# A change to a kernel

A Trainium2 kernel in raw Bass. Each change is traced through the code before it is run; then its result is given, and at the end why.

## The inputs

The reference program's inputs, by name, type and shape:

~~~text
x: float32 [4, 256, 128]
ctx_1024: float32 [4, 512, 128]
g_xattn: float32 [1]
g_ffn: float32 [1]
L0_xattn_ln_g: float32 [128]
L0_xattn_ln_b: float32 [128]
L0_xattn_cln_g: float32 [128]
L0_xattn_cln_b: float32 [128]
L0_xattn_Wq: float32 [128, 1024]
L0_xattn_Wkv: float32 [128, 128]
L0_xattn_Wo: float32 [1024, 128]
L0_xattn_Wff1: float32 [128, 1024]
L0_xattn_Wff2: float32 [512, 128]
L0_ffn_gate_w: float32 [8, 128]
L0_ffn_correction_bias: float32 [8]
L0_ffn_Wg: float32 [8, 128, 64]
L0_ffn_Wu: float32 [8, 128, 64]
L0_ffn_Wd: float32 [8, 64, 128]
L0_ffn_Wg_s: float32 [128, 64]
L0_ffn_Wu_s: float32 [128, 64]
L0_ffn_Wd_s: float32 [64, 128]
~~~

## The kernel

This version passes the check below.

~~~python
from contextlib import ExitStack
import concourse.bass as bass
from concourse import mybir
P = 128
F32 = mybir.dt.float32
F16 = mybir.dt.float16
ALU = mybir.AluOpType
ACT = mybir.ActivationFunctionType
AX_X = mybir.AxisListType.X
def flamingo_gated_moe(nc, x, ctx_in, g_xattn, g_ffn, ln_g, ln_b, cln_g, cln_b, Wq, Wkv, Wo, Wff1, Wff2,
                       gate_wT, cbias, Wg, Wu, Wd, Wg_s, Wu_s, Wd_s, out):
    B, N, DIM = x.shape
    J = ctx_in.shape[1]
    INNER = Wq.shape[1]
    DH = Wkv.shape[1] // 2
    H = INNER // DH
    FF = Wff2.shape[0]
    E, _, I = Wg.shape
    NG, TKG, TOPK, ROUTE_SCALE = 4, 2, 4, 2.5
    EPG = E // NG
    assert DIM == P and 2 * DH == P and 2 * I == P and J % P == 0 and N % P == 0
    EPS = 1e-5
    SM_SCALE = DH ** -0.5
    SHIFT = 16.0
    TOK = B * N
    XT = TOK // P
    CT = B * J // P
    IT = N // P
    JT = J // P
    HP = H // 2
    FT = FF // P
    EP = E // 2
    CH = 512
    VW = 2 * DH + 1
    MB = 3
    OW = DH + 1
    UNITS = B * HP
    CHUNKS = 2 * UNITS
    PSLOTS = 6
    LAG = 2
    LEAD = 3
    QLEAD = LEAD + 2
    GP = 2
    GROUPS = HP // GP
    with ExitStack() as stack:
        def sb(name, shape, dt=F32):
            return stack.enter_context(nc.sbuf_tensor(name, shape, dt))
        def sem(name):
            return stack.enter_context(nc.semaphore(name))
        psM = stack.enter_context(nc.psum_tensor("psM", [P, MB, 512], F32))
        psS = stack.enter_context(nc.psum_tensor("psS", [P, 4, 512], F32))
        psO = stack.enter_context(nc.psum_tensor("psO", [P, 512], F32))
        banks = [psM[:, i, :] for i in range(MB)] + [psS[:, i, :] for i in range(4)] + [psO[:, :]]
        xs = sb("xs", [P, XT, DIM])
        yx = sb("yx", [P, XT, DIM])
        cs = sb("cs", [P, CT, DIM])
        stats = sb("stats", [P, XT + CT, 6])
        mv = sb("mv", [P, XT + CT, 2])
        vare = sb("vare", [P, XT + CT])
        std = sb("std", [P, XT + CT])
        rstd = sb("rstd", [P, XT + CT])
        xnT = sb("xnT", [P, TOK])
        cnT = sb("cnT", [P, B * J])
        wq = sb("wq", [P, INNER])
        wkk = sb("wkk", [P, 2 * DH])
        wv = sb("wv", [P, DH])
        wo = sb("wo", [P, HP, DIM])
        wf1 = sb("wf1", [P, 2 * FF])
        wf2 = sb("wf2", [P, FT, DIM])
        wg = sb("wg", [P, E, I])
        wu = sb("wu", [P, E, I])
        wd = sb("wd", [P, EP, DIM])
        wgs = sb("wgs", [P, I])
        wus = sb("wus", [P, I])
        wds = sb("wds", [I, DIM])
        gw = sb("gw", [P, E])
        cb = sb("cb", [P, E])
        lnp = sb("lnp", [P, 4])
        gates = sb("gates", [P, 2])
        tg = sb("tg", [P, 2])
        ident = sb("ident", [P, P])
        ident16 = sb("ident16", [P, P], F16)
        lower = sb("lower", [P, E, E])
        esel = sb("esel", [2 * E, EP, 2, I], F16)
        qa = sb("qa", [P, 2, H, N], F16)
        qb = sb("qb", [DH + 1, 2, H, N], F16)
        ka = sb("ka", [P, B * J], F16)
        kb = sb("kb", [DH + 1, B * J], F16)
        vm = sb("vm", [P, CT, VW], F16)
        mx = sb("mx", [P, B, IT, H])
        c16 = sb("c16", [P, B, IT, H], F16)
        cT = sb("cT", [2 * GP, 2, GROUPS, N], F16)
        p32 = sb("p32", [P, 4, 2 * CH])
        ph = sb("ph", [P, PSLOTS, 2 * CH], F16)
        pl = sb("pl", [P, PSLOTS, 2 * CH], F16)
        rden = sb("rden", [P, 2, 2, IT])
        on = sb("on", [P, 2, IT, H, DH])
        oT = sb("oT", [P, HP, 2, N])
        act_g = sb("act_g", [P, 2, N])
        act_u = sb("act_u", [P, 2, N])
        ffT = sb("ffT", [P, FT, TOK])
        hS = sb("hS", [I, TOK])
        cmpA = sb("cmpA", [P, IT, E, E])
        cmpB = sb("cmpB", [P, IT, E, E])
        es = sb("es", [P, IT, E])
        sc = sb("sc", [P, IT, E])
        scc = sb("scc", [P, IT, E])
        grp = sb("grp", [P, IT, NG])
        gsel = sb("gsel", [P, IT, NG])
        choice = sb("choice", [P, IT, E])
        rank = sb("rank", [P, IT, E])
        grank = sb("grank", [P, IT, NG])
        wsum = sb("wsum", [P, IT])
        cw = sb("cw", [P, IT, E])
        cw16 = sb("cw16", [P, IT, 2 * E], F16)
        cwT = sb("cwT", [2 * E, 2, N], F16)
        x1 = xs
        y2T = xnT
        outt = cs
        ld_x = [sem(f"ld_x{b}") for b in range(B)]
        ld_c = [sem(f"ld_c{b}") for b in range(B)]
        ld_p = sem("ld_p")
        ld_k, ld_q = sem("ld_k"), sem("ld_q")
        ld_f, ld_o, ld_m = sem("ld_f"), sem("ld_o"), sem("ld_m")
        consts = sem("consts")
        chain = sem("chain")
        tg_ready = sem("tg_ready")
        idents = sem("idents")
        var_ready = [sem(f"var{b}_ready") for b in range(B)]
        std_ready = [sem(f"std{b}_ready") for b in range(B)]
        rs_ready = [sem(f"rs{b}_ready") for b in range(B)]
        zx_ready = [sem(f"zx{b}_ready") for b in range(B)]
        zc_ready = [sem(f"zc{b}_ready") for b in range(B)]
        ready = [sem(f"bank{k}_ready") for k in range(8)]
        xnT_ready, cnT_ready = sem("xnT_ready"), sem("cnT_ready")
        ka_ready, kb_ready = sem("ka_ready"), sem("kb_ready")
        vh_ready, vl_ready = sem("vh_ready"), sem("vl_ready")
        qh_ready, ql_ready = sem("qh_ready"), sem("ql_ready")
        qb_ready = [[sem(f"qb{s}_{g}_ready") for g in range(GROUPS)] for s in range(2)]
        crow_ready = [[sem(f"crow{s}_{g}_ready") for g in range(GROUPS)] for s in range(2)]
        mx_ready = sem("mx_ready")
        c16_ready, cT_ready = sem("c16_ready"), sem("cT_ready")
        s_ready = sem("s_ready")
        ph_ready = sem("ph_ready")
        p32_ready = sem("p32_ready")
        pl_dve, pl_pool = sem("pl_dve"), sem("pl_pool")
        o_ready, on_ready = sem("o_ready"), sem("on_ready")
        oT_ready = sem("oT_ready")
        th_ready = sem("th_ready")
        gated = sem("gated")
        scaled = sem("scaled")
        x1_ready = sem("x1_ready")
        y_var_ready, y_std_ready = sem("y_var_ready"), sem("y_std_ready")
        y2_ready, y2T_ready = sem("y2_ready"), sem("y2T_ready")
        es_ready, cw_ready, cwT_ready = sem("es_ready"), sem("cw_ready"), sem("cwT_ready")
        out_ready, stored = sem("out_ready"), sem("stored")
        tasks, bank_of, order = [], [], []
        phase = []
        def task(*t):
            order.append(("task", len(tasks)))
            bank_of.append(len(tasks) % (MB if now == 1 else 8))
            tasks.append(t)
            phase.append(now)
        def maxima(u):
            b, hp = u // HP, u % HP
            return [("M", b, 2 * hp + h, it) for h in range(2) for it in range(IT)] if u < UNITS else []
        def emit(*ts):
            for t in ts:
                if t[0] in ("STAT", "ROOT", "NORM", "NEG", "ST", "SQ", "RTA", "RTB", "RTC"):
                    order.append(t)
                else:
                    task(*t)
        now = 0
        emit(("STAT", 0), ("ROOT", 0), ("NORM", 0), ("XT", 0), ("CT", 0), ("STAT", 1), ("K", 0), ("Q", 0, 0), ("Q", 0, 1),
             ("ROOT", 1), ("NORM", 1), *maxima(0), ("Q", 0, 2), *maxima(1), ("NEG", 0, 0), ("STAT", 2), ("C", 0, 0),
             ("STAT", 3), ("V", 0), ("ROOT", 2), ("ROOT", 3), ("Q", 0, 3), ("Q", 0, 4), *maxima(2), ("XT", 1), ("CT", 1))
        now = 1
        side = [[] for _ in range(UNITS + LAG)]
        def at(u, *ts):
            side[u].extend(ts)
        for b in range(1, B):
            at(HP * (b - 1), ("K", b))
            at(HP * (b - 1) + 1, ("V", b))
        at(1, ("NORM", 2))
        at(4, ("XT", 2))
        at(5, ("CT", 2))
        at(6, ("NORM", 3))
        at(10, ("XT", 3))
        at(11, ("CT", 3))
        for b, u in ((0, 1), (1, 5), (2, 10), (3, 18)):
            for ft in range(FT):
                at(u + ft, ("F", b, ft))
        for b in range(B - 1):
            s = HP * (b + 1) + LAG
            at(s, ("T", b, 0, 0), ("T", b, 0, 1))
            at(s + 1, ("T", b, 1, 0), ("T", b, 1, 1))
            if b < B - 2:
                at(s + 2, ("W", IT * b))
                at(s + 3, ("W", IT * b + 1))
                at(s + 4, ("ST", b))
                at(s + 5, ("SQ", b), ("YT", b))
                at(s + 6, ("L", b), ("E", b, 0))
                at(s + 7, ("RTA", b), ("E", b, 1))
                at(s + 8, ("RTB", b), ("E", b, 2))
                at(s + 9, ("RTC", b), ("E", b, 3))
                at(s + 10, ("CWT", b), ("E", b, 4))
                at(s + 11, ("CB", b, 0), ("CB", b, 1))
                at(s + 12, ("D", IT * b))
                at(s + 13, ("D", IT * b + 1))
            else:
                at(s + 1, ("W", IT * b))
                at(s + 2, ("W", IT * b + 1), ("ST", b))
                at(s + 3, ("SQ", b), ("YT", b))
                at(s + 4, ("L", b), ("E", b, 0))
                at(s + 5, ("RTA", b), ("E", b, 1))
                at(s + 6, ("RTB", b), ("E", b, 2))
                at(s + 7, ("RTC", b), ("E", b, 3))
        for u in range(UNITS + LAG):
            ms = maxima(u + LEAD)
            if u < UNITS:
                order.append(("S", u, 0))
            if u % GP == GP - 1 and u + GP < UNITS:
                emit(("C", (u + GP) // HP, (u + GP) % HP // GP))
            emit(*ms[:2])
            if 1 <= u <= UNITS:
                order.append(("PL", 2 * u - 1))
            if u >= LAG:
                order.append(("PV", u - LAG, 0))
            if u < UNITS:
                order.append(("S", u, 1))
            emit(*ms[2:])
            if ms and (u + LEAD) % GP == GP - 1:
                emit(("NEG", (u + LEAD) // HP, (u + LEAD) % HP // GP))
            if u >= LAG:
                order.append(("PV", u - LAG, 1))
                order.append(("O", u - LAG))
            if u + QLEAD < UNITS:
                emit(("Q", (u + QLEAD) // HP, (u + QLEAD) % HP))
            emit(*side[u])
        now = 2
        b, c = B - 1, B - 2
        emit(("T", b, 0, 0), ("T", b, 0, 1), ("T", b, 1, 0), ("T", b, 1, 1), ("W", IT * b), ("W", IT * b + 1), ("ST", b),
             ("CWT", c), ("E", c, 4), ("SQ", b), ("CB", c, 0), ("CB", c, 1), ("YT", b), ("L", b), ("RTA", b),
             ("E", b, 0), ("E", b, 1), ("RTB", b), ("RTC", b), ("E", b, 2), ("E", b, 3), ("E", b, 4), ("D", IT * c), ("D", IT * c + 1),
             ("CWT", b), ("CB", b, 0), ("CB", b, 1), ("D", IT * b), ("D", IT * b + 1))
        def before(n, kinds):
            return sum(1 for t in tasks[:n] if t[0] in kinds)
        def stands(n):
            return ready[bank_of[n]], sum(1 for m in range(n + 1) if bank_of[m] == bank_of[n])
        def read_out(n):
            t = tasks[n]
            same = before(n, (t[0],)) + 1
            return {"XT": xnT_ready, "CT": cnT_ready, "K": kb_ready, "V": vl_ready, "Q": ql_ready, "M": mx_ready,
                    "C": cT_ready, "T": oT_ready, "W": x1_ready, "YT": y2T_ready, "L": es_ready, "F": gated,
                    "E": gated, "CB": scaled, "CWT": cwT_ready, "D": out_ready}[t[0]], \
                (nth(n) if t[0] in ("F", "E") else same)
        def nth(n):
            return before(n, ("F", "E")) + 1
        def gated_by(*t):
            return nth(tasks.index(t))
        def scaled_by(c, p):
            return before(tasks.index(("CB", c, p // 2)), ("CB",)) + 1
        pooled = {n for n in range(CHUNKS) if n % 8 != 3}
        def wait_split(eng, n):
            if n in pooled:
                eng.wait_ge(pl_pool, sum(1 for m in pooled if m <= n))
            else:
                eng.wait_ge(pl_dve, n + 1 - sum(1 for m in pooled if m <= n))
        block = stack.enter_context(nc.Block())
        c_t = ctx_in.rearrange("b (t p) d -> p (b t) d", p=P)
        @block.sync
        def _(sp):
            x_t = x.rearrange("b (t p) d -> p (b t) d", p=P)
            for b in range(B):
                sp.dma_start(xs[:, IT * b:IT * (b + 1), :], x_t[:, IT * b:IT * (b + 1), :]).then_inc(ld_x[b], 16)
                if b > 0:
                    sp.dma_start(cs[:, JT * b:JT * (b + 1), :], c_t[:, JT * b:JT * (b + 1), :]).then_inc(ld_c[b], 16)
                if b == 0:
                    sp.dma_start(wkk[:, 0:DH], Wkv[:, 0:DH]).then_inc(ld_k, 16)
                    sp.dma_start(wkk[:, DH:2 * DH], Wkv[:, 0:DH]).then_inc(ld_k, 16)
                    sp.dma_start(wv[:, :], Wkv[:, DH:2 * DH]).then_inc(ld_k, 16)
                    sp.dma_start(wq[:, :], Wq).then_inc(ld_q, 16)
            sp.dma_start(wf1[:, :], Wff1).then_inc(ld_f, 16)
            for b in range(B):
                for g in range(GROUPS):
                    hs = slice(2 * GP * g, 2 * GP * (g + 1))
                    sp.wait_ge(ql_ready, HP * b + GP * (g + 1))
                    if b >= 2:
                        sp.wait_ge(s_ready, 2 * (HP * (b - 2) + GP * (g + 1)))
                    sp.dma_start(qb[0:DH, b % 2, hs, :], qa[0:DH, b % 2, hs, :]).then_inc(qb_ready[b % 2][g], 16)
                    sp.wait_ge(cT_ready, GROUPS * b + g + 1)
                    sp.dma_start(qb[DH:DH + 1, b % 2, hs, :], cT[:, b % 2, g, :]).then_inc(crow_ready[b % 2][g], 16)
                    if b == 0 and g == 1:
                        sp.dma_start(wo[:, :, :], Wo.rearrange("(p r) d -> r p d", r=P)).then_inc(ld_o, 16)
                        sp.dma_start(wf2[:, :, :], Wff2.rearrange("(p r) d -> r p d", r=P)).then_inc(ld_o, 16)
                        sp.dma_start(wg[:, :, :], Wg.rearrange("e h i -> h e i")).then_inc(ld_m, 16)
                        sp.dma_start(wu[:, :, :], Wu.rearrange("e h i -> h e i")).then_inc(ld_m, 16)
                        sp.dma_start(wd[:, :, :], Wd.rearrange("(p e) i d -> (e i) p d", e=2)).then_inc(ld_m, 16)
                        sp.dma_start(wgs[:, :], Wg_s).then_inc(ld_m, 16)
                        sp.dma_start(wus[:, :], Wu_s).then_inc(ld_m, 16)
                        sp.dma_start(wds[:, :], Wd_s).then_inc(ld_m, 16)
                        sp.dma_start(gw[:, :], gate_wT).then_inc(ld_m, 16)
                        sp.dma_start(cb[:, :], cbias.rearrange("(a e) -> a e", a=1).broadcast_to([P, E])).then_inc(ld_m, 16)
            o_t = out.rearrange("b (t p) d -> p (b t) d", p=P)
            for t in range(XT):
                sp.wait_ge(out_ready, t + 1)
                sp.dma_start(o_t[:, t, :], outt[:, t, :]).then_inc(stored, 16)
            sp.wait_ge(stored, 16 * XT)
        @block.gpsimd
        def _(pool):
            nc.gpsimd.memset(ident[:, :], 0.0).then_inc(idents, 1)
            nc.gpsimd.memset(ident16[:, :], 0.0).then_inc(idents, 1)
            pool.wait_ge(idents, 2)
            for m in (ident, ident16):
                nc.gpsimd.affine_select(out=m[:, :], in_=m[:, :], compare_op=ALU.not_equal, fill=1.0, base=0,
                                        pattern=[[-1, P]], channel_multiplier=1).then_inc(idents, 1)
            nc.gpsimd.memset(lower[:, :, :], 0.0).then_inc(consts, 1)
            nc.gpsimd.memset(esel[:, :, :, :], 0.0).then_inc(consts, 1)
            nc.gpsimd.memset(vm[:, :, DH:DH + 1], 1.0).then_inc(consts, 1)
            pool.wait_ge(idents, 4)
            pool.wait_ge(consts, 3)
            nc.gpsimd.memset(kb[DH:DH + 1, :], SHIFT).then_inc(consts, 1)
            pool.wait_ge(consts, 4)
            nc.gpsimd.affine_select(out=lower[:, :, :], in_=lower[:, :, :], compare_op=ALU.is_ge, fill=1.0, base=0,
                                    pattern=[[-1, E], [1, E]], channel_multiplier=0).then_inc(consts, 1)
            nc.gpsimd.affine_select(out=esel[:, :, :, :], in_=esel[:, :, :, :], compare_op=ALU.not_equal, fill=1.0,
                                    base=0, pattern=[[-2, EP], [-1, 2], [0, I]], channel_multiplier=1).then_inc(consts, 1)
            pool.wait_ge(consts, 6)
            nc.gpsimd.affine_select(out=esel[:, :, :, :], in_=esel[:, :, :, :], compare_op=ALU.not_equal, fill=1.0,
                                    base=-E, pattern=[[-2, EP], [-1, 2], [0, I]], channel_multiplier=1).then_inc(consts, 1)
            for item in order:
                if item[0] == "NORM" and item[1] > 0:
                    b = item[1]
                    pool.wait_ge(rs_ready[b], 1)
                    for i in range(IT * b, IT * (b + 1)):
                        last = nc.gpsimd.tensor_scalar(yx[:, i, :], xs[:, i, :], mv[:, i, 0:1], rstd[:, i:i + 1],
                                                       ALU.subtract, ALU.mult)
                    last.then_inc(zx_ready[b], 1)
                    for i in range(JT * b, JT * (b + 1)):
                        last = nc.gpsimd.tensor_scalar(cs[:, i, :], cs[:, i, :], mv[:, XT + i, 0:1],
                                                       rstd[:, XT + i:XT + i + 1], ALU.subtract, ALU.mult)
                    last.then_inc(zc_ready[b], 1)
                elif item[0] == "S":
                    n = 2 * item[1] + item[2]
                    if n in pooled:
                        if n >= PSLOTS:
                            pool.wait_ge(o_ready, item[1] - 2)
                        pool.wait_ge(ph_ready, n + 1)
                        nc.gpsimd.tensor_tensor(pl[:, n % PSLOTS, :], p32[:, n % 4, :], ph[:, n % PSLOTS, :],
                                                ALU.subtract).then_inc(pl_pool, 1)
        @block.tensor
        def _(pe):
            def mm(o, l, r, start=True, stop=True):
                return nc.tensor.matmul(o, l, r, start=start, stop=stop)
            pe.wait_ge(idents, 4)
            for item in order:
                if item[0] == "S":
                    _, u, jp = item
                    n, b, hp = 2 * u + jp, u // HP, u % HP
                    if hp % GP == 0 and jp == 0:
                        pe.wait_ge(qb_ready[b % 2][hp // GP], 16 * (b // 2 + 1))
                        pe.wait_ge(crow_ready[b % 2][hp // GP], 16 * (b // 2 + 1))
                        pe.wait_ge(kb_ready, b + 1)
                    if n == 0:
                        pe.wait_ge(consts, 7)
                    if n < 2:
                        for k in range(MB + 2 * n, MB + 2 * n + 2):
                            first = [m for m in range(len(tasks)) if bank_of[m] == k and phase[m] == 0]
                            pe.wait_ge(*read_out(first[-1]))
                    else:
                        pe.wait_ge(ph_ready, n - 1)
                    for j in range(2):
                        k0 = b * J + (2 * jp + j) * P
                        o = psS[:, 2 * (n % 2) + j, :]
                        mm(o, ka[:, k0:k0 + P], qa[:, b % 2, 2 * hp:2 * hp + 2, :], stop=False)
                        last = mm(o, kb[:, k0:k0 + P], qb[:, b % 2, 2 * hp:2 * hp + 2, :], start=False)
                    last.then_inc(s_ready, 1)
                elif item[0] == "PV":
                    _, u, h = item
                    b = u // HP
                    if h == 0:
                        wait_split(pe, 2 * u)
                        wait_split(pe, 2 * u + 1)
                        pe.wait_ge(ph_ready, 2 * u + 2)
                        pe.wait_ge(vl_ready, b + 1)
                        if u >= 1:
                            pe.wait_ge(on_ready, u)
                        else:
                            first = [m for m in range(len(tasks)) if bank_of[m] == MB + 4 and phase[m] == 0]
                            pe.wait_ge(*read_out(first[-1]))
                    for it in range(IT):
                        g = (h * IT + it) * OW
                        o = psO[:, g:g + OW]
                        for jt in range(JT):
                            n = (2 * u + jt // 2) % PSLOTS
                            c0 = (jt % 2) * CH + h * N + it * P
                            v = vm[:, JT * b + jt, :]
                            mm(o, ph[:, n, c0:c0 + P], v[:, 0:OW], start=(jt == 0), stop=False)
                            mm(o[:, 0:DH], ph[:, n, c0:c0 + P], v[:, OW:VW], start=False, stop=False)
                            last = mm(o, pl[:, n, c0:c0 + P], v[:, 0:OW], start=False, stop=(jt == JT - 1))
                    if h == 1:
                        last.then_inc(o_ready, 1)
                elif item[0] == "task":
                    n = item[1]
                    t, k = tasks[n], bank_of[n]
                    o, b, c = banks[k], t[1], t[1]
                    earlier = [m for m in range(n) if bank_of[m] == k]
                    if k < MB or (earlier and phase[earlier[-1]] == phase[n]):
                        if earlier:
                            pe.wait_ge(*read_out(earlier[-1]))
                    elif k < MB + 4 and phase[n] == 2:
                        pe.wait_ge(ph_ready, CHUNKS)
                    elif phase[n] == 2:
                        pe.wait_ge(on_ready, UNITS)
                    if t[0] == "XT":
                        pe.wait_ge(zx_ready[b], 1)
                        for i in range(IT):
                            last = nc.tensor.transpose(o[:, i * P:(i + 1) * P], yx[:, IT * b + i, :], ident[:, :])
                    elif t[0] == "CT":
                        pe.wait_ge(zc_ready[b], 1)
                        for i in range(JT):
                            last = nc.tensor.transpose(o[:, i * P:(i + 1) * P], cs[:, JT * b + i, :], ident[:, :])
                    elif t[0] == "K":
                        if b == 0:
                            pe.wait_ge(ld_k, 48)
                        pe.wait_ge(cnT_ready, b + 1)
                        last = mm(o, wkk[:, :], cnT[:, b * J:(b + 1) * J])
                    elif t[0] == "V":
                        pe.wait_ge(cnT_ready, b + 1)
                        for i in range(JT):
                            k0 = b * J + i * P
                            last = mm(o[:, i * DH:(i + 1) * DH], cnT[:, k0:k0 + P], wv[:, :])
                    elif t[0] == "Q":
                        if b == 0:
                            pe.wait_ge(ld_q, 16)
                        pe.wait_ge(xnT_ready, b + 1)
                        last = mm(o[:, 0:N], wq[:, t[2] * P:(t[2] + 1) * P], xnT[:, b * N:(b + 1) * N])
                    elif t[0] == "M":
                        _, _, h, it = t
                        pe.wait_ge(ka_ready, b + 1)
                        pe.wait_ge(ql_ready, HP * b + h // 2 + 1)
                        last = mm(o, qa[:, b % 2, h, it * P:(it + 1) * P], ka[:, b * J:(b + 1) * J])
                    elif t[0] == "C":
                        g = t[2]
                        hs = slice(2 * GP * g, 2 * GP * (g + 1))
                        pe.wait_ge(c16_ready, GROUPS * b + g + 1)
                        o16 = o.bitcast(F16)
                        for it in range(IT):
                            last = nc.tensor.transpose(o16[0:2 * GP, it * P:(it + 1) * P], c16[:, b, it, hs], ident16[:, :])
                    elif t[0] == "F":
                        ft = t[2]
                        pe.wait_ge(ld_f, 16)
                        pe.wait_ge(xnT_ready, b + 1)
                        rhs = xnT[:, b * N:(b + 1) * N]
                        mm(o[:, 0:N], wf1[:, FF + ft * P:FF + (ft + 1) * P], rhs)
                        last = mm(o[:, N:2 * N], wf1[:, ft * P:(ft + 1) * P], rhs)
                    elif t[0] == "T":
                        _, _, it, half = t
                        pe.wait_ge(on_ready, HP * (b + 1))
                        for i in range(4):
                            hp = 4 * half + i
                            last = nc.tensor.transpose(
                                o[:, i * P:(i + 1) * P],
                                on[:, b % 2, it, 2 * hp:2 * hp + 2, :].rearrange("p h d -> p (h d)"), ident[:, :])
                    elif t[0] == "W":
                        tt = t[1]
                        pe.wait_ge(gated, gated_by("F", tt // IT, FT - 1))
                        pe.wait_ge(ld_o, 32)
                        tc = slice(tt * P, (tt + 1) * P)
                        for ft in range(FT):
                            mm(o[:, 0:DIM], ffT[:, ft, tc], wf2[:, ft, :], start=(ft == 0), stop=False)
                        pe.wait_ge(oT_ready, 2 * (tt + 1))
                        for hp in range(HP):
                            last = mm(o[:, 0:DIM], oT[:, hp, tt // IT % 2, (tt % IT) * P:(tt % IT + 1) * P], wo[:, hp, :],
                                      start=False, stop=(hp == HP - 1))
                    elif t[0] == "YT":
                        pe.wait_ge(y2_ready, c + 1)
                        for i in range(IT):
                            last = nc.tensor.transpose(o[:, i * P:(i + 1) * P], yx[:, IT * c + i, :], ident[:, :])
                    elif t[0] == "L":
                        pe.wait_ge(ld_m, 128)
                        pe.wait_ge(y2T_ready, c + 1)
                        for i in range(IT):
                            t0 = c * N + i * P
                            last = mm(o[:, i * E:(i + 1) * E], y2T[:, t0:t0 + P], gw[:, :])
                    elif t[0] == "E":
                        p, rows, rhs = t[2], P if t[2] < EP else I, y2T[:, c * N:(c + 1) * N]
                        for half, (we, ws) in enumerate(((wg, wgs), (wu, wus))):
                            w = we[:, 2 * p:2 * p + 2, :].rearrange("h e i -> h (e i)") if p < EP else ws[:, :]
                            last = mm(o[0:rows, half * N:(half + 1) * N], w, rhs)
                    elif t[0] == "CWT":
                        pe.wait_ge(cw_ready, c + 1)
                        o16 = o.bitcast(F16)
                        for i in range(IT):
                            last = nc.tensor.transpose(o16[0:2 * E, i * P:(i + 1) * P], cw16[:, i, :], ident16[:, :])
                    elif t[0] == "CB":
                        pe.wait_ge(cwT_ready, c + 1)
                        for i in range(2):
                            last = mm(o[:, i * N:(i + 1) * N], esel[:, 2 * t[2] + i, :, :].rearrange("k e i -> k (e i)"),
                                      cwT[:, c % 2, :])
                    elif t[0] == "D":
                        tt = t[1]
                        tc = slice(tt * P, (tt + 1) * P)
                        pe.wait_ge(gated, gated_by("E", tt // IT, EP))
                        mm(o[:, 0:DIM], hS[:, tc], wds[:, :], stop=False)
                        for p in range(EP):
                            pe.wait_ge(scaled, scaled_by(tt // IT, p))
                            last = mm(o[:, 0:DIM], ffT[:, p, tc], wd[:, p, :], start=False, stop=(p == EP - 1))
                    last.then_inc(ready[k], 1)
        @block.scalar
        def _(act):
            act.dma_start(cs[:, 0:JT, :], c_t[:, 0:JT, :]).then_inc(ld_c[0], 16)
            act.dma_start(lnp[:, 0:1], ln_g.rearrange("(d a) -> d a", a=1)).then_inc(ld_p, 16)
            act.dma_start(lnp[:, 1:2], ln_b.rearrange("(d a) -> d a", a=1)).then_inc(ld_p, 16)
            act.dma_start(lnp[:, 2:3], cln_g.rearrange("(d a) -> d a", a=1)).then_inc(ld_p, 16)
            act.dma_start(lnp[:, 3:4], cln_b.rearrange("(d a) -> d a", a=1)).then_inc(ld_p, 16)
            act.dma_start(gates[:, 0:1], g_xattn.rearrange("(a e) -> a e", a=1).broadcast_to([P, 1])).then_inc(ld_p, 16)
            act.dma_start(gates[:, 1:2], g_ffn.rearrange("(a e) -> a e", a=1).broadcast_to([P, 1])).then_inc(ld_p, 16)
            def sqrt_of(sl):
                return nc.scalar.activation(std[:, sl], vare[:, sl], ACT.Sqrt)
            for item in order:
                if item[0] == "ROOT":
                    b = item[1]
                    act.wait_ge(var_ready[b], 1)
                    sqrt_of(slice(XT + JT * b, XT + JT * (b + 1)))
                    sqrt_of(slice(IT * b, IT * (b + 1))).then_inc(std_ready[b], 1)
                    if b == 0:
                        act.wait_ge(ld_p, 96)
                    if b == B - 1:
                        nc.scalar.activation(tg[:, :], gates[:, :], ACT.Tanh).then_inc(tg_ready, 1)
                elif item[0] == "SQ":
                    c = item[1]
                    act.wait_ge(y_var_ready, c + 1)
                    sqrt_of(slice(IT * c, IT * (c + 1))).then_inc(y_std_ready, 1)
                elif item[0] == "S":
                    _, u, jp = item
                    n = 2 * u + jp
                    act.wait_ge(s_ready, n + 1)
                    if n >= 4:
                        wait_split(act, n - 4)
                    if n >= PSLOTS:
                        act.wait_ge(o_ready, u - 2)
                    src = psS[:, 2 * (n % 2):2 * (n % 2) + 2, :]
                    nc.scalar.activation(p32[:, n % 4, :].rearrange("p (j c) -> p j c", j=2), src, ACT.Exp,
                                         scale=SM_SCALE).then_inc(p32_ready, 1)
                    nc.scalar.activation(ph[:, n % PSLOTS, :].rearrange("p (j c) -> p j c", j=2), src, ACT.Exp,
                                         scale=SM_SCALE).then_inc(ph_ready, 1)
                elif item[0] == "task":
                    n = item[1]
                    t = tasks[n]
                    o, b, c = banks[bank_of[n]], t[1], t[1]
                    if t[0] == "CT":
                        act.wait_ge(*stands(n))
                        nc.scalar.activation(cnT[:, b * J:(b + 1) * J], o, ACT.Identity, bias=lnp[:, 3:4],
                                             scale=lnp[:, 2:3]).then_inc(cnT_ready, 1)
                    elif t[0] == "K":
                        act.wait_ge(*stands(n))
                        nc.scalar.activation(ka[:, b * J:(b + 1) * J], o, ACT.Copy).then_inc(ka_ready, 1)
                    elif t[0] == "V":
                        act.wait_ge(*stands(n))
                        nc.scalar.activation(vm[:, JT * b:JT * (b + 1), 0:DH],
                                             o[:, 0:JT * DH].rearrange("p (t d) -> p t d", d=DH),
                                             ACT.Copy).then_inc(vh_ready, 1)
                    elif t[0] == "Q":
                        p, s = t[2], b % 2
                        if b >= 2 and p % GP == 0:
                            act.wait_ge(qb_ready[s][p // GP], 16 * (b // 2))
                        act.wait_ge(*stands(n))
                        nc.scalar.activation(qa[0:DH, s, 2 * p, :], o[0:DH, 0:N], ACT.Copy)
                        nc.scalar.activation(qa[0:DH, s, 2 * p + 1, :], o[DH:P, 0:N], ACT.Copy).then_inc(qh_ready, 1)
                    elif t[0] in ("F", "E"):
                        act.wait_ge(*stands(n))
                        g, rows = nth(n), (I if t[0] == "E" and t[2] == EP else P)
                        if g > 2:
                            act.wait_ge(gated, g - 2)
                        nc.scalar.activation(act_g[0:rows, g % 2, :], o[0:rows, 0:N], ACT.Tanh, scale=0.5).then_inc(th_ready, 1)
                    elif t[0] == "T":
                        _, _, it, half = t
                        act.wait_ge(*stands(n))
                        if b >= 2:
                            act.wait_ge(x1_ready, IT * (b - 1))
                        nc.scalar.activation(oT[:, 4 * half:4 * half + 4, b % 2, it * P:(it + 1) * P],
                                             o.rearrange("p (h c) -> p h c", h=4), ACT.Copy).then_inc(oT_ready, 1)
                    elif t[0] == "L":
                        act.wait_ge(*stands(n))
                        if c >= 1:
                            act.wait_ge(cw_ready, c)
                        nc.scalar.activation(es[:, :, :], o[:, 0:IT * E].rearrange("p (t e) -> p t e", e=E), ACT.Exp,
                                             scale=-1.0).then_inc(es_ready, 1)
                    elif t[0] == "CWT":
                        act.wait_ge(*stands(n))
                        if c >= 2:
                            act.wait_ge(scaled, scaled_by(c - 2, EP - 1))
                        nc.scalar.activation(cwT[:, c % 2, :], o.bitcast(F16)[0:2 * E, 0:N], ACT.Copy).then_inc(cwT_ready, 1)
        @block.vector
        def _(dve):
            done = [0]
            def step(ins):
                done[0] += 1
                ins.then_inc(chain, 1)
                dve.wait_ge(chain, done[0])
            def statistics(tiles):
                for i, src in tiles:
                    last = nc.vector.bn_stats(stats[:, i, :], src)
                step(last)
                for i, _ in tiles:
                    last = nc.vector.bn_aggr(mv[:, i, :], stats[:, i, :])
                step(last)
            def plus_eps(sl):
                return nc.vector.tensor_scalar(vare[:, sl], mv[:, sl, 1], EPS, None, ALU.add)
            def inverse(sl):
                return nc.vector.reciprocal(rstd[:, sl], std[:, sl])
            def normalise(dst, src, i):
                return nc.vector.tensor_scalar(dst, src, mv[:, i, 0:1], rstd[:, i:i + 1], ALU.subtract, ALU.mult)
            pair = [P, IT, E, E]
            def route_groups(c):
                gpair = [P, IT, NG, NG]
                dve.wait_ge(es_ready, c + 1)
                step(nc.vector.tensor_scalar(es[:, :, :], es[:, :, :], 1.0, None, ALU.add))
                step(nc.vector.reciprocal(sc[:, :, :], es[:, :, :]))
                step(nc.vector.tensor_tensor(scc[:, :, :], sc[:, :, :],
                                             cb[:, :].unsqueeze(1).broadcast_to([P, IT, E]), ALU.add))
                step(nc.vector.tensor_reduce(grp[:, :, :], scc[:, :, :].rearrange("p t (g m) -> p t g m", m=EPG),
                                             AX_X, ALU.add))
                other, own = grp[:, :, :].unsqueeze(2).broadcast_to(gpair), grp[:, :, :].unsqueeze(3).broadcast_to(gpair)
                a, bb = cmpA[:, :, 0:NG, 0:NG], cmpB[:, :, 0:NG, 0:NG]
                nc.vector.tensor_tensor(a, other, own, ALU.is_gt)
                step(nc.vector.tensor_tensor(bb, other, own, ALU.is_equal))
                step(nc.vector.tensor_tensor(bb, bb, lower[:, 0:NG, 0:NG].unsqueeze(1).broadcast_to(gpair), ALU.mult))
                step(nc.vector.tensor_tensor(a, a, bb, ALU.add))
                step(nc.vector.tensor_reduce(grank[:, :, :], a, AX_X, ALU.add))
                step(nc.vector.tensor_scalar(gsel[:, :, :], grank[:, :, :], float(TKG), None, ALU.is_lt))
                step(nc.vector.tensor_tensor(choice[:, :, :].rearrange("p t (g m) -> p t g m", m=EPG),
                                             scc[:, :, :].rearrange("p t (g m) -> p t g m", m=EPG),
                                             gsel[:, :, :].unsqueeze(3).broadcast_to([P, IT, NG, EPG]), ALU.mult))
            def route_ranks(c):
                other, own = choice[:, :, :].unsqueeze(2).broadcast_to(pair), choice[:, :, :].unsqueeze(3).broadcast_to(pair)
                nc.vector.tensor_tensor(cmpA[:, :, :, :], other, own, ALU.is_gt)
                step(nc.vector.tensor_tensor(cmpB[:, :, :, :], other, own, ALU.is_equal))
                step(nc.vector.tensor_tensor(cmpB[:, :, :, :], cmpB[:, :, :, :],
                                             lower[:, :, :].unsqueeze(1).broadcast_to(pair), ALU.mult))
                step(nc.vector.tensor_tensor(cmpA[:, :, :, :], cmpA[:, :, :, :], cmpB[:, :, :, :], ALU.add))
                step(nc.vector.tensor_reduce(rank[:, :, :], cmpA[:, :, :, :], AX_X, ALU.add))
                step(nc.vector.tensor_scalar(rank[:, :, :], rank[:, :, :], float(TOPK), None, ALU.is_lt))
            def route_weights(c):
                step(nc.vector.tensor_tensor(sc[:, :, :], sc[:, :, :], rank[:, :, :], ALU.mult))
                step(nc.vector.tensor_reduce(wsum[:, :], sc[:, :, :], AX_X, ALU.add))
                step(nc.vector.tensor_scalar(wsum[:, :], wsum[:, :], 1e-20, None, ALU.add))
                step(nc.vector.reciprocal(wsum[:, :], wsum[:, :]))
                step(nc.vector.tensor_scalar(wsum[:, :], wsum[:, :], ROUTE_SCALE, None, ALU.mult))
                step(nc.vector.tensor_tensor(cw[:, :, :], sc[:, :, :], wsum[:, :].unsqueeze(2).broadcast_to([P, IT, E]),
                                             ALU.mult))
                if c >= 1:
                    dve.wait_ge(cwT_ready, c)
                step(nc.vector.tensor_copy(cw16[:, :, 0:E], cw[:, :, :]))
                nc.vector.tensor_tensor(cw16[:, :, E:2 * E], cw[:, :, :], cw16[:, :, 0:E],
                                        ALU.subtract).then_inc(cw_ready, 1)
            for item in order:
                if item[0] == "STAT":
                    b = item[1]
                    dve.wait_ge(ld_x[b], 16)
                    dve.wait_ge(ld_c[b], 16)
                    xt, ct = range(IT * b, IT * (b + 1)), range(JT * b, JT * (b + 1))
                    statistics([(i, xs[:, i, :]) for i in xt] + [(XT + i, cs[:, i, :]) for i in ct])
                    plus_eps(slice(XT + JT * b, XT + JT * (b + 1)))
                    sl = slice(IT * b, IT * (b + 1))
                    nc.vector.tensor_scalar(vare[:, sl], mv[:, sl, 1], 1.0 + EPS, EPS * EPS, ALU.mult,
                                            ALU.add).then_inc(var_ready[b], 1)
                elif item[0] == "ROOT":
                    b = item[1]
                    dve.wait_ge(std_ready[b], 1)
                    inverse(slice(XT + JT * b, XT + JT * (b + 1)))
                    last = inverse(slice(IT * b, IT * (b + 1)))
                    if b > 0:
                        last.then_inc(rs_ready[b], 1)
                    else:
                        step(last)
                elif item[0] == "NORM" and item[1] == 0:
                    for i in range(IT):
                        last = normalise(yx[:, i, :], xs[:, i, :], i)
                    last.then_inc(zx_ready[0], 1)
                    for i in range(JT):
                        last = normalise(cs[:, i, :], cs[:, i, :], XT + i)
                    last.then_inc(zc_ready[0], 1)
                    dve.wait_ge(ld_p, 96)
                elif item[0] == "NEG":
                    _, b, g = item
                    hs = slice(2 * GP * g, 2 * GP * (g + 1))
                    dve.wait_ge(mx_ready, 2 * GP * IT * (GROUPS * b + g + 1))
                    nc.vector.tensor_scalar(c16[:, b, :, hs], mx[:, b, :, hs], -1.0 / SHIFT, None,
                                            ALU.mult).then_inc(c16_ready, 1)
                elif item[0] == "ST":
                    c = item[1]
                    dve.wait_ge(x1_ready, IT * (c + 1))
                    statistics([(i, x1[:, i, :]) for i in range(IT * c, IT * (c + 1))])
                    plus_eps(slice(IT * c, IT * (c + 1))).then_inc(y_var_ready, 1)
                elif item[0] == "SQ":
                    c = item[1]
                    dve.wait_ge(y_std_ready, c + 1)
                    step(inverse(slice(IT * c, IT * (c + 1))))
                    for i in range(IT * c, IT * (c + 1)):
                        last = normalise(yx[:, i, :], x1[:, i, :], i)
                    last.then_inc(y2_ready, 1)
                elif item[0] == "RTA":
                    route_groups(item[1])
                elif item[0] == "RTB":
                    route_ranks(item[1])
                elif item[0] == "RTC":
                    route_weights(item[1])
                elif item[0] == "PL":
                    n = item[1]
                    if n not in pooled:
                        if n >= PSLOTS:
                            dve.wait_ge(o_ready, n // 2 - 2)
                        dve.wait_ge(ph_ready, n + 1)
                        nc.vector.tensor_tensor(pl[:, n % PSLOTS, :], p32[:, n % 4, :], ph[:, n % PSLOTS, :],
                                                ALU.subtract).then_inc(pl_dve, 1)
                elif item[0] == "O":
                    u = item[1]
                    b, hp = u // HP, u % HP
                    dve.wait_ge(o_ready, u + 1)
                    if b >= 2 and hp == 0:
                        dve.wait_ge(oT_ready, 4 * (b - 1))
                    o = psO[:, 0:2 * IT * OW].rearrange("p (h t w) -> p h t w", h=2, w=OW)
                    step(nc.vector.reciprocal(rden[:, u % 2, :, :], o[:, :, :, DH]))
                    nc.vector.tensor_tensor(
                        on[:, b % 2, :, 2 * hp:2 * hp + 2, :].rearrange("p t h d -> p h t d"), o[:, :, :, 0:DH],
                        rden[:, u % 2, :, :].unsqueeze(3).broadcast_to([P, 2, IT, DH]), ALU.mult).then_inc(on_ready, 1)
                elif item[0] == "task":
                    n = item[1]
                    t = tasks[n]
                    o, b, c = banks[bank_of[n]], t[1], t[1]
                    if t[0] == "XT":
                        dve.wait_ge(*stands(n))
                        nc.vector.tensor_scalar(xnT[:, b * N:(b + 1) * N], o[:, 0:N], lnp[:, 0:1], lnp[:, 1:2],
                                                ALU.mult, ALU.add).then_inc(xnT_ready, 1)
                    elif t[0] == "K":
                        dve.wait_ge(ka_ready, b + 1)
                        cols = slice(b * J, (b + 1) * J)
                        nc.vector.tensor_tensor(kb[0:DH, cols], o[0:DH, :], ka[0:DH, cols],
                                                ALU.subtract).then_inc(kb_ready, 1)
                    elif t[0] == "V":
                        dve.wait_ge(vh_ready, b + 1)
                        nc.vector.tensor_tensor(vm[:, JT * b:JT * (b + 1), OW:VW],
                                                o[:, 0:JT * DH].rearrange("p (t d) -> p t d", d=DH),
                                                vm[:, JT * b:JT * (b + 1), 0:DH], ALU.subtract).then_inc(vl_ready, 1)
                    elif t[0] == "Q":
                        p, s = t[2], b % 2
                        dve.wait_ge(qh_ready, HP * b + p + 1)
                        nc.vector.tensor_tensor(qa[DH:P, s, 2 * p, :], o[0:DH, 0:N], qa[0:DH, s, 2 * p, :], ALU.subtract)
                        nc.vector.tensor_tensor(qa[DH:P, s, 2 * p + 1, :], o[DH:P, 0:N], qa[0:DH, s, 2 * p + 1, :],
                                                ALU.subtract).then_inc(ql_ready, 1)
                    elif t[0] == "M":
                        _, _, h, it = t
                        dve.wait_ge(*stands(n))
                        nc.vector.tensor_reduce(mx[:, b, it, h:h + 1], o, AX_X, ALU.max).then_inc(mx_ready, 1)
                    elif t[0] == "C":
                        g = t[2]
                        dve.wait_ge(*stands(n))
                        if b >= 2:
                            dve.wait_ge(crow_ready[b % 2][g], 16 * (b // 2))
                        nc.vector.tensor_copy(cT[:, b % 2, g, :], o.bitcast(F16)[0:2 * GP, 0:N]).then_inc(cT_ready, 1)
                    elif t[0] == "W":
                        tt = t[1]
                        dve.wait_ge(*stands(n))
                        dve.wait_ge(tg_ready, 1)
                        nc.vector.scalar_tensor_tensor(x1[:, tt, :], o[:, 0:DIM], tg[:, 0:1], xs[:, tt, :],
                                                       ALU.mult, ALU.add).then_inc(x1_ready, 1)
                    elif t[0] == "YT":
                        dve.wait_ge(*stands(n))
                        nc.vector.tensor_copy(y2T[:, c * N:(c + 1) * N], o[:, 0:N]).then_inc(y2T_ready, 1)
                    elif t[0] in ("F", "E"):
                        g, rows = nth(n), (I if t[0] == "E" and t[2] == EP else P)
                        dst = hS[:, b * N:(b + 1) * N] if rows == I else ffT[:, t[2], b * N:(b + 1) * N]
                        dve.wait_ge(th_ready, g)
                        step(nc.vector.scalar_tensor_tensor(act_u[0:rows, g % 2, :], act_g[0:rows, g % 2, :], 1.0,
                                                            o[0:rows, 0:N], ALU.add, ALU.mult))
                        nc.vector.scalar_tensor_tensor(dst, o[0:rows, N:2 * N], 0.5, act_u[0:rows, g % 2, :],
                                                       ALU.mult, ALU.mult).then_inc(gated, 1)
                    elif t[0] == "CB":
                        dve.wait_ge(*stands(n))
                        dve.wait_ge(gated, gated_by("E", c, 2 * t[2] + 1))
                        hid = ffT[:, 2 * t[2]:2 * t[2] + 2, c * N:(c + 1) * N]
                        nc.vector.tensor_tensor(hid, hid, o.rearrange("p (e c) -> p e c", e=2), ALU.mult).then_inc(scaled, 1)
                    elif t[0] == "D":
                        dve.wait_ge(*stands(n))
                        nc.vector.scalar_tensor_tensor(outt[:, t[1], :], o[:, 0:DIM], tg[:, 1:2], x1[:, t[1], :],
                                                       ALU.mult, ALU.add).then_inc(out_ready, 1)
_INS = ["x", "ctx_1024", "g_xattn", "g_ffn", "L0_xattn_ln_g", "L0_xattn_ln_b", "L0_xattn_cln_g", "L0_xattn_cln_b",
        "L0_xattn_Wq", "L0_xattn_Wkv", "L0_xattn_Wo", "L0_xattn_Wff1", "L0_xattn_Wff2", "L0_ffn_gate_w",
        "L0_ffn_correction_bias", "L0_ffn_Wg", "L0_ffn_Wu", "L0_ffn_Wd", "L0_ffn_Wg_s", "L0_ffn_Wu_s", "L0_ffn_Wd_s"]
def kernel(**inputs):
    import numpy as _np
    import concourse.bacc as _bacc
    from concourse import mybir as _mybir
    from concourse.bass_utils import run_bass_kernel_spmd as _run
    nc = _bacc.Bacc("TRN2", target_bir_lowering=False, num_devices=1)
    arrays, args = {}, []
    for name in _INS:
        a = _np.asarray(inputs[name])
        if name == "L0_ffn_gate_w":
            a = a.T
        a = _np.ascontiguousarray(a)
        arrays[f"in_{name}"] = a
        args.append(nc.dram_tensor(f"in_{name}", a.shape, _mybir.dt.from_np(a.dtype), kind="ExternalInput").ap())
    shape = _np.asarray(inputs["x"]).shape
    args.append(nc.dram_tensor("out_x", shape, _mybir.dt.float32, kind="ExternalOutput").ap())
    flamingo_gated_moe(nc, *args)
    r = _run(nc, [arrays], core_ids=[0])
    return r.results[0]["out_x"]
~~~

## The check

Each version is built for the chip and then run in the instruction-level simulator with its race detector on. The run must end, and the outputs must be finite and agree with the reference within bounds. A version can fail by a data race, a semaphore race, a deadlock, NaN or inf, wrong values, a read of memory that it has not written, or a refusal by the build. The simulator fills memory that was never written with NaN and refuses most reads of bytes that still belong to an earlier tile.

## Change 1, to the kernel above

~~~diff
--- before.py
+++ after.py
@@ -38,9 +38,9 @@
     CHUNKS = 2 * UNITS
     PSLOTS = 6
     LAG = 2
-    LEAD = 3
+    LEAD = 2
     QLEAD = LEAD + 2
-    GP = 2
+    GP = 1
     GROUPS = HP // GP
     with ExitStack() as stack:
         def sb(name, shape, dt=F32):
@@ -171,13 +171,14 @@
                 else:
                     task(*t)
         now = 0
-        emit(("STAT", 0), ("ROOT", 0), ("NORM", 0), ("XT", 0), ("CT", 0), ("STAT", 1), ("K", 0), ("Q", 0, 0), ("Q", 0, 1),
-             ("ROOT", 1), ("NORM", 1), *maxima(0), ("Q", 0, 2), *maxima(1), ("NEG", 0, 0), ("STAT", 2), ("C", 0, 0),
-             ("STAT", 3), ("V", 0), ("ROOT", 2), ("ROOT", 3), ("Q", 0, 3), ("Q", 0, 4), *maxima(2), ("XT", 1), ("CT", 1))
+        emit(("STAT", 0), ("ROOT", 0), ("NORM", 0), ("XT", 0), ("CT", 0), ("STAT", 1), ("STAT", 2), ("K", 0), ("Q", 0, 0),
+             ("ROOT", 1), ("NORM", 1), ("ROOT", 2), *maxima(0), ("NEG", 0, 0), ("Q", 0, 1), ("C", 0, 0), ("STAT", 3),
+             *maxima(1), ("NEG", 0, 1), ("ROOT", 3), ("Q", 0, 2), ("V", 0))
         now = 1
         side = [[] for _ in range(UNITS + LAG)]
         def at(u, *ts):
             side[u].extend(ts)
+        at(0, ("XT", 1), ("CT", 1), ("Q", 0, 3))
         for b in range(1, B):
             at(HP * (b - 1), ("K", b))
             at(HP * (b - 1) + 1, ("V", b))
@@ -198,9 +199,9 @@
                 at(s + 2, ("W", IT * b))
                 at(s + 3, ("W", IT * b + 1))
                 at(s + 4, ("ST", b))
-                at(s + 5, ("SQ", b), ("YT", b))
-                at(s + 6, ("L", b), ("E", b, 0))
-                at(s + 7, ("RTA", b), ("E", b, 1))
+                at(s + 5, ("SQ", b))
+                at(s + 6, ("YT", b))
+                at(s + 7, ("L", b), ("E", b, 0), ("RTA", b), ("E", b, 1))
                 at(s + 8, ("RTB", b), ("E", b, 2))
                 at(s + 9, ("RTC", b), ("E", b, 3))
                 at(s + 10, ("CWT", b), ("E", b, 4))
~~~

### Trace

1. The diff, in order.
 - Constants: LEAD 3 to 2 (so QLEAD 5 to 4), GP 2 to 1 (so GROUPS 4 to 8). These touch `cT`, the `qb_ready` and `crow_ready` lists, the `hs` slices and the NEG/C thresholds.
 - Prologue: `Q` 0..2 and maxima 0..1 only, two NEG, one C; `XT 1`, `CT 1` leave; STAT/ROOT items move.
 - `at(0, ("XT", 1), ("CT", 1), ("Q", 0, 3))` goes to the head of side[0].
 - Side list of batch b: SQ at s+5, YT at s+6, L, E0, RTA, E1 at s+7.

2. Sizes implied by the code: 4 batches, HP = 8, H = 16, N = 256, IT = 2, J = 512, JT = 4, DH = 64, UNITS = 32, FT = 4, E = 8, EP = 4. Does GP = 1 still fit?
 - `cT` is [2, 2, 8, 256] F16, so 8192 bytes per partition against 4096 before.
 - Inputs, stats and normalised tensors (xs through cnT): 29728. Weights and parameters (wq through tg): 22368, running total 52096. ident, ident16, lower, esel: 2048, giving 54144. qa and qb: 32768, giving 86912. ka, kb, vm: 12320, giving 99232. mx and c16: 768, giving 100000. cT: 108192. p32, ph, pl: 40960, giving 149152. rden, on, oT: 32800, giving 181952. act_g, act_u: 186048. ffT, hS: 206528. cmpA and cmpB: 207552. Routing smalls and cwT: 1576, giving 209128.
 - The Trainium skill puts usable SBUF at about 208 KiB = 212992 bytes after the descriptor scratch, so about 3.8 KiB remain. It fits.

3. Semaphores: the two lists grow from 8 to 16 each. The total counts to about 110, below the 256 that the Trainium skill gives per core. No refusal here.

4. New shapes with GP = 1. C writes `o16[0:2, ...]` from `c16[:, b, it, hs]` with hs two heads wide; the DVE copies `[0:2, 0:N]` to `cT[:, b % 2, g, :]`; SP sends two rows of 256 into `qb[DH:DH + 1, b % 2, hs, :]`, 512 elements on each side. Partition starts stay 0 and 64. NEG waits `2 * GP * IT * (GROUPS * b + g + 1)` = 4(g+1) for batch 0, and each maxima list holds 4 tasks. The sums agree.

5. Prologue by hand. Maxima(0) needs `ql_ready` 1, given by Q 0; maxima(1) needs 2, given by Q 1, which is emitted before it. C 0,0 needs `c16_ready` 1, whose NEG comes after maxima(0)'s four M. STAT 2 precedes ROOT 2, and STAT 3 precedes ROOT 3. The phase 0 order of Q is 0, 1, 2. At its end `qh_ready` and `ql_ready` can both reach 3, and no wait is circular.

6. First trip of the main loop, u = 0, by emission order: `S 0,0`; then, since `u % GP == GP - 1` holds, C(0,1); `emit(*ms[:2])` M(0,4,0), M(0,4,1); `S 0,1`; M(0,5,0), M(0,5,1); NEG(0,2); `if u + QLEAD < UNITS` emits Q(0, 4); last `emit(*side[u])`, which gives XT 1, CT 1, Q(0,3), K 1.
 Question: do Q(0,3) and Q(0,4) come in the order the counts expect? They do not. Q(0,4) is emitted before side[0], so the Q order is 0, 1, 2, 4, 3.

7. What counts on that order? On the ACT, each Q ends with `.then_inc(qh_ready, 1)`. Q(0,4), fourth in program order, brings it to 4; Q(0,3) later brings it to 5. The DVE at Q(0,4) runs `dve.wait_ge(qh_ready, HP * b + p + 1)` = 0 + 4 + 1 = 5. So the DVE stands at Q(0,4) until the ACT has copied Q(0,3).

8. Can the ACT reach Q(0,3)? After Q(0,4) its items are CT 1 and then Q(0,3), which begins with `act.wait_ge(*stands(n))`, so it needs the PE's Q(0,3) matmul.

9. Can the PE issue that matmul? In phase 1, `bank_of.append(len(tasks) % (MB if now == 1 else 8))` with MB = 3. Tasks Q(0,4), XT 1, CT 1, Q(0,3) are consecutive, with indices m, m+1, m+2, m+3. Hence Q(0,3) has the same bank as Q(0,4), and no task lies between on that bank. The PE code takes `if k < MB ...: if earlier: pe.wait_ge(*read_out(earlier[-1]))`. For Q(0,4), `read_out` is `ql_ready` with `same` = before(Q) + 1 = 3 + 1 = 4.

10. Who raises `ql_ready` to 4? Only the DVE's second subtraction of a Q task. Three come from Q 0, 1, 2; the fourth is Q(0,4), the item on which the DVE is held in step 7. The loop closes:
 - the PE before Q(0,3) needs `ql_ready` >= 4;
 - the DVE before raising it to 4 needs `qh_ready` >= 5;
 - the ACT before raising it to 5 needs the PE's Q(0,3).
 Could another increment break it? `qh_ready` and `ql_ready` are raised only in these Q branches, and each engine takes `order` in sequence, so a later Q such as Q(0,5) at u = 1 cannot jump ahead.

11. Does anything fail before? The PE's XT 1 and CT 1 reuse banks of the M tasks at m-2 and m-1, and those M reads precede Q(0,4) on the DVE, so they finish. The ACT's exponentials of chunks 0 and 1 need `s_ready` 1 and 2; S 0,0 waits for `qb_ready[0][0]`, `crow_ready[0][0]`, `kb_ready` 1 and the phase 0 read-outs, all met by the prologue. S 0,1 waits for its own banks' read-outs too. So the machine arrives at the Q pair without an earlier unordered access.

12. Remaining places. M(0,6,0) at u = 1 waits `ql_ready` 4, a count that would belong to Q(0,4) rather than the Q(0,3) it reads; a wrong pairing, but the PE never gets there. The moved side list keeps SQ before YT before L before RTA, so `y2_ready`, `y2T_ready` and `es_ready` have their producers ahead of them.

13. Weighing. The three-engine cycle rests on program order and fixed counts, so it holds on every schedule; the mispaired M wait lies behind it. Space and semaphores fit. The forecast is a deadlock in trip u = 0, with the PE held before Q(0,3), the DVE at Q(0,4) and the ACT at Q(0,3).

Verdict before the run: it deadlocks (chance of passing: 2 in 100).

### Result

The version deadlocked.

~~~text
DeadlockException: Deadlock detected!
simulate(): machine quiescent with 37 timeline(s) still parked — deadlock:
  core 0 I-275: parked on SemWait { wait: SyncWait { sync_type: semaphore, id: 190, ant_name: Some("ph_ready"), wait_mode: sem_ge_imm, wait_value: Some(3), wait_reg: None }, receive_overhead_ns: 35 }
  core 0 I-3964: parked on SemWait { wait: SyncWait { sync_type: semaphore, id: 138, ant_name: Some("bank0_ready"), wait_mode: sem_ge_imm, wait_value: Some(5), wait_reg: None }, receive_overhead_ns: 8 }
[cut]
~~~

## Trying a fix

Step 10 holds: `bank0_ready` at 5 is the ACT's wait for Q(0,3), and `ph_ready` at 3 fits the Pool's `S 1,0` behind it; the list is cut. Q(0,3) must precede Q(0,4), so the prologue emits all `QLEAD` projections, which also mends step 12's M wait.

~~~diff
--- before.py
+++ after.py
@@ -174,10 +174,10 @@
         emit(("STAT", 0), ("ROOT", 0), ("NORM", 0), ("XT", 0), ("CT", 0), ("STAT", 1), ("STAT", 2), ("K", 0), ("Q", 0, 0),
              ("ROOT", 1), ("NORM", 1), ("ROOT", 2), *maxima(0), ("NEG", 0, 0), ("Q", 0, 1), ("C", 0, 0), ("STAT", 3),
-             *maxima(1), ("NEG", 0, 1), ("ROOT", 3), ("Q", 0, 2), ("V", 0))
+             *maxima(1), ("NEG", 0, 1), ("ROOT", 3), ("Q", 0, 2), ("V", 0), ("Q", 0, 3))
         now = 1
         side = [[] for _ in range(UNITS + LAG)]
         def at(u, *ts):
             side[u].extend(ts)
-        at(0, ("XT", 1), ("CT", 1), ("Q", 0, 3))
+        at(0, ("XT", 1), ("CT", 1))
         for b in range(1, B):
             at(HP * (b - 1), ("K", b))
~~~

The Q order becomes 0, 1, 2, 3, 4, so each `qh_ready` and `ql_ready` count names its own projection. Q(0,3) is task 16 on bank 0 and waits for Q(0,1)'s read-out; V stays task 15 on bank 7, and the first task of phase 1 takes bank 2. C, NEG and the moved side items still follow their producers. The remaining risk is a hidden race under `GP = 1` or the narrow SBUF margin. Chance of passing: 90 in 100.

The patched version passed the check.

The pass confirms that the rising Q order removes the deadlock and that neither `GP = 1` nor the moved side items hid a second fault in the simulator; the patched version was not run on a chip. The patch cures the fault. It gives up only the move of Q(0,3) into trip 0; the rest of the change stays. Emitting `side[u]` before the trip's lead Q would also give the right Q order, but was not tried.

## Why change 1 failed

The rule comes from the code: `qh_ready` and `ql_ready` count finished Q tasks, while `HP * b + p + 1` derives the awaited count from the projection number, so for each count to name its own projection, Q tasks must stand in `order` by rising p within rising batches. The swapped pair closed into a deadlock because both tasks use bank 0 with no task between them on it; on different banks the swap alone would not close that cycle, but the M wait of step 12 would still be mispaired. Before the change the prologue emitted Q 0 to 4, and the first trip went on with Q(0,5). A chip would be expected to hang too, since the same waits cannot be met (not run).

The trace in hindsight. The forecast was right, by the real cause. Steps 6 to 10 decided it, and they hold. The count of 110 semaphores in step 3 also recounts.

The builds and the pass settle that the space was accepted. The wrong pairing of step 12, M(0,6,0) waiting for `ql_ready` 4 while it reads Q(0,3), is real in the failing version but never reached; the patched version lacks it, because there the fourth Q task is Q(0,3).

To carry over. When a change moves a task between a prologue and a per-trip side list, write out the resulting task order and check it against every wait whose count is computed from the task's own index, and against which tasks then share a bank.
